# A change to a kernel

A Trainium2 kernel in raw Bass. Each change is traced through the code before it is run; then its result is given, and at the end why.

## The inputs

From the reference program:

~~~python
kernel_name = 'mk_xattn_ffn_d1_seqx_r4_9cdcb7'
~~~

The reference program's inputs, by name, type and shape:

~~~text
x: float32 [16, 128, 1024]
ctx_4096: float32 [16, 128, 1024]
L0_ffn_gate_codes: int32 [2752, 1024]
L0_ffn_gate_scales: float32 [2752, 16]
L0_ffn_up_codes: int32 [2752, 1024]
L0_ffn_up_scales: float32 [2752, 16]
L0_ffn_down_codes: int32 [1024, 2752]
L0_ffn_down_scales: float32 [1024, 43]
~~~

## The kernel

This version passes the check below. Parts that the changes do not touch are left out, as marked.

~~~python
from contextlib import ExitStack
import concourse.bass as bass
from concourse import mybir
F32 = mybir.dt.float32
F32R = mybir.dt.float32r
I32 = mybir.dt.int32
BF16 = mybir.dt.bfloat16
ALU = mybir.AluOpType
ACT = mybir.ActivationFunctionType
AX = mybir.AxisListType
P = 128
HEADS = 8
BLOCK = 64
EPS = 1e-5
WIDE = 512
XS = 4
LR = 4
LINES = [(0.30380716919898987, 1.1266502141952515), (0.1301555633544922, 0.12570476531982422),
         (0.09966795146465302, 0.014562471769750118), (0.09105003625154495, 0.0),
         (0.08134990185499191, -0.0017696022987365723), (0.09180294722318649, -0.02929653413593769),
         (0.12190717458724976, -0.16882604360580444), (0.2770431637763977, -1.2163453102111816)]
CENTRE = 7.0
class Batch:
    def __init__(self, p, j):
        self.n = p * XS + j
        self.xslot, self.xround = j % XS, p + j // XS
        self.slot, self.round = j % 2, p * (XS // 2) + j // 2
class Steps:
    def __init__(self, sem):
        self.sem, self.base, self.local = sem, 0, 0
    def mark(self, ins):
        ins.then_inc(self.sem, 1)
        self.local += 1
        return self.base + self.local
    def enter(self, p, per, first=0):
        start = self.base + self.local - first * per
        self.base, self.local, self.start, self.per = p * per + start, 0, start, per
    def leave(self, end):
        assert self.local == self.per, (self.local, self.per)
        self.base, self.local = self.start + end * self.per, 0
def wait(eng, sem, value):
    if not (isinstance(value, int) and value <= 0):
        eng.wait_ge(sem, value)
def xattn_ffn(nc, x, ctx, gu_codes, gu_scales, d_codes, d_scales, out):
    B, C, N = x.shape
    T = B * C
    GU = gu_codes.shape[0]
    KT = d_codes.shape[0]
    HT = N // P
    TB = T // WIDE
    TT = T // P
    HALF = P // 2
    QT = WIDE // P
    FULL = KT - 1
    ITEM = HT * P
    assert C == P and ITEM == N and GU == 2 * FULL + 1 and N == 2 * WIDE and T == TB * WIDE
    assert QT == XS and B % XS == 0 and B >= 2 * XS and FULL % 2 == 1 and TB == 4
    NI = GU + KT
    x1_dram = nc.dram_tensor("x1_scratch", (B, P, N), F32).ap()
    wd_dram = nc.dram_tensor("wd_scratch", (KT, P, N), F32).ap()
    inter_dram = nc.dram_tensor("inter_scratch", (TT, P, KT, P), F32).ap()
    with ExitStack() as st:
        def sb(name, shape, dt):
            return st.enter_context(nc.sbuf_tensor(name, shape, dt))
        def sem(name):
            return st.enter_context(nc.semaphore(name))
        with nc.sbuf_tensor("early1", [P, 2 * HT * T], F32) as early1, nc.sbuf_tensor("early2", [P, 8 * ITEM], F32) as early2:
            pass
        R1 = sb("R1", [P, 2 * HT * T], F32R)
        R2 = sb("R2", [P, 8 * ITEM], F32R)
        F = sb("F", [P, 15 * N], F32)
# ... lines 72 to 80 left out
        mv2 = sb("mv2", [P, 2], F32)
        credit = sb("credit", [P, 16], F32)
        veps = sb("veps", [P, 1], F32)
        veps2 = sb("veps2", [P, 1], F32)
        rstd = sb("rstd", [P, 1], F32)
        rstd2 = sb("rstd2", [P, 1], F32)
        nmr = sb("nmr", [P, 1], F32)
        nmr2 = sb("nmr2", [P, 1], F32)
        nkmax = sb("nkmax", [P, 1], F32)
        ksum = sb("ksum", [P, 1], F32)
        rksum = [sb(f"rksum{s}", [P, 1], F32) for s in range(2)]
        rden = sb("rden", [P, HT * HEADS], F32)
        kvs = sb("kvs", [P, P], F32)
        banks = [st.enter_context(nc.psum_tensor(f"bank{i}", [P, 2, WIDE], F32)) for i in range(4)]
        xh, xl = [R1[:, :].rearrange("p (b q t n) -> p b q t n", b=TB, q=2, t=HT)[:, :, q] for q in range(2)]
        wgu = R2[:, :].rearrange("p (s q g n) -> p s q g n", s=2, q=2, g=2)
        def f(i, n=1):
            return F[:, i * N:(i + n) * N]
        codes = [f(0).bitcast(I32), f(1).bitcast(I32)]
        scales = [f(2), f(3)]
        code7 = [f(4).bitcast(BF16)[:, s * N:(s + 1) * N] for s in range(2)]
        lines = [f(5 + i) for i in range(LR)]
        low, high = f(9), f(10)
        w = [f(11), f(12)]
        silu = [F[:, 13 * N + s * WIDE:13 * N + (s + 1) * WIDE] for s in range(2)]
        inter = [F[:, 14 * N + s * WIDE:14 * N + (s + 1) * WIDE] for s in range(2)]
        xs, cs = [f(13), f(9), f(0), f(12)], [f(14), f(1)]
        x1 = [f(2), f(3)]
        expq = [f(4), f(11)]
        expk, expkT, ctxT, rdenw, x2 = f(5), f(6), f(7), f(8), f(10)
        pCtxT, pAttn, pX2T = [banks[i][:, :, :].rearrange("p a n -> p (a n)") for i in (0, 2, 3)]
        pRdenT, pExpkT = pAttn, pCtxT
        pDen = banks[1][:, 0, 0:HT * HEADS]
        pKV = banks[1][:, 1, 0:P]
        SLICES = B // XS
        SL = N // SLICES
        assert 4 * N <= 2 * HT * WIDE and 7 * 2 * SL + SL <= 4 * ITEM
        at0 = 3 * 2 * HT * WIDE
        fcodes = early1[:, at0:at0 + 2 * N].bitcast(I32).rearrange("p (i n) -> p i n", i=2)
        fscales = early1[:, at0 + 2 * N:at0 + 4 * N].rearrange("p (i n) -> p i n", i=2)
        small = [early2[:, 4 * ITEM + i * 2 * SL:4 * ITEM + (i + 1) * 2 * SL].rearrange("p (i n) -> p i n", i=2) for i in range(7)]
        flines, flow, fhigh, fw = small[0:LR], small[LR], small[LR + 1], small[LR + 2]
        fcode7 = early2[:, 4 * ITEM + 14 * SL:4 * ITEM + 15 * SL].bitcast(BF16).rearrange("p (i n) -> p i n", i=2)
        HW = KT * WIDE
        IT = KT * P
        wdh, wdl = [R1[:, 0:2 * HW].rearrange("p (k q n) -> p k q n", k=KT, q=2)[:, :, q] for q in range(2)]
        WB = 2 * HT * WIDE // (2 * WIDE)
        ih = [R2[:, 0:IT], R1[:, 2 * HW:2 * HW + IT]]
        il = [R1[:, 2 * HW + IT:2 * HW + 2 * IT], R1[:, 2 * HW + 2 * IT:2 * HW + 3 * IT]]
        FS = 15
        rest = [IT, IT + WIDE, 5 * ITEM, 5 * ITEM + WIDE, 7 * ITEM, 7 * ITEM + WIDE, 4 * ITEM]
        stage = [F[:, k * WIDE:(k + 1) * WIDE] for k in range(FS)] + \
                [R2[:, a:a + WIDE].bitcast(F32) for a in rest]
        it = [F[:, FS * WIDE + s * IT:FS * WIDE + (s + 1) * IT] for s in range(2)]
        free = FS * WIDE + 2 * IT
        xo = [F[:, free + s * WIDE:free + (s + 1) * WIDE] for s in range(2)]
        yo = [F[:, free + (2 + s) * WIDE:free + (3 + s) * WIDE] for s in range(2)]
        assert 2 * HW + 3 * IT <= 2 * HT * T and IT + 2 * WIDE <= 4 * ITEM and FS + len(rest) == KT
        assert free >= 13 * N and free + 4 * WIDE <= 15 * N and IT <= 4 * ITEM
        GROUPS = [(0, 4), (4, 8), (8, 12), (12, FS), (FS, FS + 2), (FS + 2, FS + 4), (FS + 4, FS + 6), (FS + 6, KT)]
        consts_ready = sem("consts_ready")
        x_in = [sem(f"x_in{s}") for s in range(XS)]
        ctx_in = [sem(f"ctx_in{s}") for s in range(2)]
        x1_free = [sem(f"x1_free{s}") for s in range(2)]
        veps_ready, veps2_ready = sem("veps_ready"), sem("veps2_ready")
        mv_ready, rstd_ready, nmr_ready = sem("mv_ready"), sem("rstd_ready"), sem("nmr_ready")
        mv2_ready, rstd2_ready, nmr2_ready = sem("mv2_ready"), sem("rstd2_ready"), sem("nmr2_ready")
        kmax_ready, expq_ready, expk_ready = sem("kmax_ready"), sem("expq_ready"), sem("expk_ready")
        ctx_turned, ctxT_ready = sem("ctx_turned"), sem("ctxT_ready")
        expk_turned, expkT_ready = sem("expk_turned"), sem("expkT_ready")
        den_done, rden_ready, rdenw_ready = sem("den_done"), sem("rden_ready"), sem("rdenw_ready")
        rksum_ready, rden_turned = sem("rksum_ready"), sem("rden_turned")
        kv_done, kvs_ready, softq_ready = sem("kv_done"), sem("kvs_ready"), sem("softq_ready")
        attn_done, x1_ready, x2_ready = sem("attn_done"), sem("x1_ready"), sem("x2_ready")
        x2_turned, xh_ready, xl_ready = sem("x2_turned"), sem("xh_ready"), sem("xl_ready")
        fcodes_in, fscales_in, fcode7_ready = sem("fcodes_in"), sem("fscales_in"), sem("fcode7_ready")
        fline_ready, fmerged, fsum_ready = sem("fline_ready"), sem("fmerged"), sem("fsum_ready")
        fw_ready, fwh_ready, fwl_ready = sem("fw_ready"), sem("fwh_ready"), sem("fwl_ready")
        codes_in = [sem(f"codes_in{s}") for s in range(2)]
        scales_in = [sem(f"scales_in{s}") for s in range(2)]
        code7_ready, line_ready, lines_merged = sem("code7_ready"), sem("line_ready"), sem("lines_merged")
        w_ready, wh_ready, wl_ready = sem("w_ready"), sem("wh_ready"), sem("wl_ready")
        wd_stored = [sem(f"wd_stored{s}") for s in range(2)]
        gate_done, up_done, silu_ready = sem("gate_done"), sem("up_done"), sem("silu_ready")
        blocks_done = sem("blocks_done")
        up_copied = sem("up_copied")
        inter_stored = [sem(f"inter_stored{s}") for s in range(2)]
# ... lines 168 to 178 left out
        NCONST = 3
        LOOPS = B // XS - 1
        PAIRS = FULL // 2
        TILES = 2 * TT
        def batch(p, k, d):
            if isinstance(p, int) and not 0 <= p * XS + k - d < B:
                return None
            return Batch(p, k - d)
        def mixer(engine, turn, stages):
            for k in range(XS):
                turn(0, k)
            with engine.Fori(0, LOOPS) as p:
                for k in range(XS, 2 * XS):
                    turn(p, k)
            for k in range(XS, XS + stages - 1):
                turn(LOOPS, k)
        def tokens_of(v, b):
            cols = slice(b.xslot * P, (b.xslot + 1) * P)
            if isinstance(b.n, int):
                return v[:, b.xround, :, cols]
            return v[:, bass.ds(b.xround, 1), :, cols].rearrange("p o t n -> p (o t) n")
        def slice_at(p, k):
            g = p + k // XS
            return (None if isinstance(g, int) and g >= SLICES else g), k % XS
        def columns(v, g):
            return v[:, :, g * SL:(g + 1) * SL] if isinstance(g, int) else v[:, :, bass.ds(g * SL, SL)]
        block = st.enter_context(nc.Block())
        @block.sync
        def _(sp):
            def load_codes(slot, src):
                sp.dma_start(codes[slot], src).then_inc(codes_in[slot], 16)
            def load_scales(slot, src):
                sp.dma_start(scales[slot], src.unsqueeze(1).to_broadcast([2, BLOCK, ITEM])).then_inc(scales_in[slot], 16)
            def at(a, i):
                return a[i] if isinstance(i, int) else a[bass.ds(i, 1)].rearrange("o p n -> (o p) n")
            def load_item(n, slot, cod, scl, i):
                wait(sp, code7_ready, n - 1)
                load_codes(slot, at(cod, i))
                wait(sp, w_ready, n - 1)
                load_scales(slot, at(scl, i))
            def load_x(b):
                sp.dma_start(xs[b.xslot], at(x, b.n)).then_inc(x_in[b.xslot], 16)
            def load_ctx(b):
                sp.dma_start(cs[b.slot], at(ctx, b.n)).then_inc(ctx_in[b.slot], 16)
            def mixer_turn(p, k):
                b, old = batch(p, k, 0), batch(p, k, XS)
                if old:
                    sp.wait_ge(x1_ready, old.n + 1)
                if b and batch(p, k, 2):
                    load_x(b)
                    sp.wait_ge(ctx_turned, b.n - 1)
                    sp.wait_ge(expk_ready, b.n - 1)
                    load_ctx(b)
                if old:
                    sp.dma_start(at(x1_dram, old.n), x1[old.slot]).then_inc(x1_free[old.slot], 16)
# ... lines 234 to 238 left out
            for i in range(2):
                sp.dma_start(fscales[:, i, :], gu_scales[i].unsqueeze(1).to_broadcast([2, BLOCK, ITEM])).then_inc(fscales_in, 16)
            mixer(sp, mixer_turn, XS)
            load_codes(0, d_codes[0])
# ... lines 243 to 245 left out
            sp.wait_ge(x1_free[0], 16 + B // 2 * 16)
            sp.wait_ge(x2_ready, B - 1)
            load_scales(0, d_scales[0])
            mixer_turn(LOOPS, 2 * XS - 1)
            sp.wait_ge(x1_free[1], 16 + B // 2 * 16)
            sp.wait_ge(x2_ready, B)
            load_scales(1, gu_scales[2])
            def store_block(c, tb, rows=None):
                s = tb % 2
                sp.wait_ge(blocks_done, c * TB + tb + 1 + TB)
                if rows is None:
                    dst = inter_dram[tb * QT:(tb + 1) * QT, :, bass.ds(c, 1), :].rearrange("q p o n -> p (q o) n")
                    sp.dma_start(dst, inter[s].rearrange("p (q n) -> p q n", q=QT)).then_inc(inter_stored[s], 16)
                    return
                for a in range(2):
                    dst = inter_dram[tb * QT:(tb + 1) * QT, a * HALF:(a + 1) * HALF, c, :].rearrange("q p n -> p q n")
                    sp.dma_start(dst, inter[s][0:HALF, :].rearrange("p (q n) -> p q n", q=QT)).then_inc(inter_stored[s], 16)
            def store_wd(c, par):
                sp.wait_ge(w_ready, c * 3 + 3)
                sp.dma_start(at(wd_dram, c), w[par]).then_inc(wd_stored[par], 16)
# ... lines 266 to 277 left out
            def load_stage(half, g):
                a, b = GROUPS[g]
                src = wd_dram[a:b, :, half * WIDE:(half + 1) * WIDE].rearrange("k p n -> p k n")
                if a < FS:
                    dst = F[:, a * WIDE:b * WIDE].rearrange("p (k n) -> p k n", n=WIDE)
                else:
                    r = rest[a - FS]
                    dst = R2[:, r:r + (b - a) * WIDE].bitcast(F32).rearrange("p (k n) -> p k n", n=WIDE)
                sp.dma_start(dst, src).then_inc(stage_in[g], 16)
            def load_tile(t, slot, half, cols=(0, KT)):
                g = t + half * TT
                wait(sp, il_ready, g - 1)
                a, b = cols
                dst = it[slot][:, a * P:b * P].rearrange("p (k n) -> p k n", n=P)
                src = inter_dram[t] if isinstance(t, int) else \
                    inter_dram[bass.ds(t, 1)].rearrange("o p k n -> (o p) k n")
                sp.dma_start(dst, src[:, a:b, :]).then_inc(inter_in[slot], 16)
# ... lines 295 to 316 left out
            store_block(FULL, 1, HALF)
            sp.wait_ge(up_done, FULL * TB)
            load_stage(0, 4)
            load_stage(0, 5)
            store_block(FULL, 2, HALF)
            load_stage(0, 6)
            store_block(FULL, 3, HALF)
            sp.wait_ge(gate_done, TB * KT)
            load_stage(0, 7)
            for s in range(2):
# ... lines 327 to 330 left out
            def load_x1(t, slot, half):
                sp.dma_start(xo[slot], at(x1_dram, t)[:, half * WIDE:(half + 1) * WIDE]).then_inc(x1_in[slot], 16)
            def store_y(t, slot, half):
                sp.wait_ge(y_ready, t + half * TT + 1)
                sp.dma_start(at(out, t)[:, half * WIDE:(half + 1) * WIDE], yo[slot]).then_inc(y_stored[slot], 16)
            def tile_pair(q, half):
                for s in range(2):
                    t = q * 2 + s
                    load_tile(t, s, half)
                    store_y(t - 2, s, half)
                    load_x1(t, s, half)
# ... lines 342 to 358 left out
        def _(pool):
            own = Steps(pool_step)
            m = [own.mark(nc.gpsimd.memset(a, v)) for a, v in
                 ((ident[:, :], 0.0), (headmask[:, :], 1.0), (headsel[:, :], 1.0), (halfneg[:, :], -0.5), (one[:, :], 1.0), (eps[:, :], EPS))]
            pool.wait_ge(pool_step, m[-1])
            nc.gpsimd.affine_select(out=ident[:, :], in_=ident[:, :], compare_op=ALU.not_equal, fill=1.0, base=0,
                                    pattern=[[-1, P]], channel_multiplier=1).then_inc(consts_ready, 1)
            D = P // HEADS
            for a, cols in ((headmask[:, :].rearrange("p (h d) -> p h d", h=HEADS), D), (headsel[:, :].unsqueeze(2), 1)):
                k = own.mark(nc.gpsimd.affine_select(out=a, in_=a, compare_op=ALU.is_ge, fill=0.0, base=0,
                                                     pattern=[[-D, HEADS], [0, cols]], channel_multiplier=1))
                pool.wait_ge(pool_step, k)
                nc.gpsimd.affine_select(out=a, in_=a, compare_op=ALU.is_ge, fill=0.0, base=D - 1,
                                        pattern=[[D, HEADS], [0, cols]], channel_multiplier=-1).then_inc(consts_ready, 1)
            def inverse_root(mv_ready, n, dst, mid, src, mid_ready, ready):
                pool.wait_ge(mv_ready, n + 1)
                nc.gpsimd.tensor_tensor(mid, src, eps[:, :], ALU.add).then_inc(mid_ready, 1)
                pool.wait_ge(mid_ready, n + 1)
                nc.gpsimd.tensor_tensor(dst, mid, halfneg[:, :], ALU.pow).then_inc(ready, 1)
            def mixer_turn(p, k):
                a, b, c = batch(p, k, 0), batch(p, k, 3), batch(p, k, 1)
                g, j = slice_at(p, k)
                if a:
                    wait(pool, expq_ready, a.n)
                    inverse_root(mv_ready, a.n, rstd[:, :], veps[:, :], mv[:, 1:2], veps_ready, rstd_ready)
                if g is not None and j == XS - 1:
                    pool.wait_ge(fmerged, g * 6 + 6)
                    wait(pool, fwh_ready, g)
                    nc.gpsimd.tensor_tensor(fw, fhigh, flow, ALU.add).then_inc(fsum_ready, 1)
                if b:
                    wait(pool, x2_ready, b.n)
                    inverse_root(mv2_ready, b.n, rstd2[:, :], veps2[:, :], mv2[:, 1:2], veps2_ready, rstd2_ready)
                if g is not None and j == XS - 1:
                    pool.wait_ge(fscales_in, 32)
                    pool.wait_ge(fsum_ready, g + 1)
                    nc.gpsimd.tensor_tensor(fw, fw, columns(fscales, g), ALU.mult).then_inc(fw_ready, 1)
                if j == 0 and not (isinstance(p, int) and p * XS + k == 0):
                    h = p + k // XS - 1
                    pool.wait_ge(fwh_ready, h + 1)
                    nc.gpsimd.tensor_tensor(columns(wgu[:, 0, 1], h), fw, columns(wgu[:, 0, 0], h).bitcast(F32),
                                            ALU.subtract).then_inc(fwl_ready, 1)
                if c:
                    pool.wait_ge(rden_ready, c.n + 1)
                    wait(pool, rden_turned, c.n)
                    nc.gpsimd.tensor_tensor(rdenw.rearrange("p (t d) -> p t d", d=D),
                                            rden[:, :].unsqueeze(2).to_broadcast([P, HT * HEADS, D]),
                                            one[:, :].unsqueeze(2).to_broadcast([P, HT * HEADS, D]),
                                            ALU.mult).then_inc(rdenw_ready, 1)
            mixer(pool, mixer_turn, 4)
        def lines_of(act, n, s, middle=None):
            act.wait_ge(code7_ready, n + 1)
            for q in range(8):
                if q < LR:
                    wait(act, lines_merged, (n - 1) * 6 + [4, 4, 5, 6][q])
                else:
                    act.wait_ge(lines_merged, n * 6 + [1, 1, 2, 3][q - LR])
                slope, offset = LINES[q]
                nc.scalar.activation(lines[q % LR], code7[s], ACT.Copy, bias=offset, scale=slope).then_inc(line_ready, 1)
                if q == LR - 1 and middle:
                    middle()
        @block.scalar
        def _(act):
            def hi_of(n, s, c, g, par):
                act.wait_ge(w_ready, n + 1)
                wait(act, up_done, (c - 1) * TB)
                nc.scalar.activation(wgu[:, par, 0, g], w[s], ACT.Copy).then_inc(wh_ready, 1)
            def flines_of(g, qs):
                if 0 in qs:
                    act.wait_ge(fcodes_in, 16)
                    nc.scalar.activation(fcode7, columns(fcodes, g), ACT.Copy, bias=-CENTRE).then_inc(fcode7_ready, 1)
                act.wait_ge(fcode7_ready, g + 1)
                for q in qs:
                    wait(act, fmerged, (g - 1) * 6 + [4, 4, 5, 6][q] if q < LR else g * 6 + [1, 1, 2, 3][q - LR])
                    slope, offset = LINES[q]
                    nc.scalar.activation(flines[q % LR], fcode7, ACT.Copy, bias=offset, scale=slope).then_inc(fline_ready, 1)
            def mixer_turn(p, k):
                a, b, c = batch(p, k, 0), batch(p, k, 3), batch(p, k, 2)
                g, j = slice_at(p, k)
                if a:
                    act.wait_ge(nmr_ready, a.n + 1)
                    wait(act, attn_done, a.n - 1)
                    nc.scalar.activation(expq[a.slot], xs[a.xslot], ACT.Exp, bias=nmr[:, :], scale=rstd[:, :]).then_inc(expq_ready, 1)
                    act.wait_ge(kmax_ready, a.n + 1)
                    wait(act, expk_turned, a.n)
                    wait(act, rksum_ready, a.n)
                    nc.scalar.activation(expk, cs[a.slot], ACT.Exp, bias=nkmax[:, :], accum_out=ksum[:, :]).then_inc(expk_ready, 1)
                if g is not None and j == 0:
                    flines_of(g, range(LR))
                if g is not None and j == 1:
                    flines_of(g, range(LR, 8))
                if g is not None and j == XS - 1:
                    act.wait_ge(fw_ready, g + 1)
                    nc.scalar.activation(columns(wgu[:, 0, 0], g), fw, ACT.Copy).then_inc(fwh_ready, 1)
                if b:
                    act.wait_ge(x2_turned, b.n + 1)
                    nc.scalar.copy(tokens_of(xh, b), pX2T.rearrange("p (t n) -> p t n", t=HT)).then_inc(xh_ready, 1)
                if a:
                    act.wait_ge(ctx_turned, a.n + 1)
                    wait(act, kv_done, a.n)
                    nc.scalar.copy(ctxT, pCtxT).then_inc(ctxT_ready, 1)
                    act.wait_ge(expk_turned, a.n + 1)
                    nc.scalar.copy(expkT, pExpkT).then_inc(expkT_ready, 1)
                if c:
                    act.wait_ge(nmr2_ready, c.n + 1)
                    nc.scalar.activation(x2, x1[c.slot], ACT.Identity, bias=nmr2[:, :], scale=rstd2[:, :]).then_inc(x2_ready, 1)
            mixer(act, mixer_turn, 2)
            def silu_of(c, tb):
                act.wait_ge(gate_done, c * TB + tb + 1)
                act.wait_ge(blocks_done, c * TB + tb - 1 + TB)
                nc.scalar.activation(silu[tb % 2], banks[tb][:, 0, :], ACT.Silu).then_inc(silu_ready, 1)
            def chunk_pair(p, first=0):
                for j in range(2):
                    c = p * 2 + j
                    n = p * 6 + 2 + 3 * j
                    if j >= first:
                        lines_of(act, n, j)
                    silu_of(c, 0)
                    lines_of(act, n + 1, 1 - j)
                    silu_of(c, 1)
                    lines_of(act, n + 2, j, lambda: hi_of(n + 1, 1 - j, c + 1, 0, 1 - j))
                    hi_of(n + 2, j, c + 1, 1, 1 - j)
                    silu_of(c, 2)
                    silu_of(c, 3)
            def last_turns():
                mixer_turn(LOOPS, XS + 1)
                mixer_turn(LOOPS, XS + 2)
            act.wait_ge(kv_done, B)
            act.wait_ge(rden_turned, B)
            lines_of(act, 2, 0, last_turns)
            chunk_pair(0, 1)
            with act.Fori(1, PAIRS) as p:
                chunk_pair(p)
            c = FULL - 1
            lines_of(act, NI - 3, 0)
            silu_of(c, 0)
            lines_of(act, NI - 2, 1)
            hi_of(NI - 2, 1, FULL, 0, 1)
            silu_of(c, 1)
            lines_of(act, NI - 1, 0)
            silu_of(c, 2)
            silu_of(c, 3)
            def last_block(tb):
                s = tb % 2
                act.wait_ge(gate_done, FULL * TB + tb + 1)
                act.wait_ge(blocks_done, FULL * TB + tb - 1 + TB)
                nc.scalar.activation(silu[s][0:HALF, :], banks[tb][0:HALF, 0, :], ACT.Silu).then_inc(silu_ready, 1)
                act.wait_ge(inter_stored[s], 16 * (2 * FULL + 2 * (tb // 2)))
                nc.scalar.copy(inter[s][0:HALF, :], banks[tb][HALF:P, 0, :]).then_inc(up_copied, 1)
            def split_weights(half, a=0, b=KT):
                for k in range(a, b):
                    for g, (start, _) in enumerate(GROUPS):
                        if start == k:
                            act.wait_ge(stage_in[g], 16 * (half + 1))
                    if half:
                        act.wait_ge(down_step, KT * (TT - 1) + k + 1)
                    nc.scalar.copy(wdh[:, k, :], stage[k]).then_inc(wdh_ready, 1)
            def split_tile(g, slot, uses):
                act.wait_ge(inter_in[slot], uses)
                wait(act, down_step, (g - 1) * KT)
                nc.scalar.copy(ih[slot], it[slot]).then_inc(ih_ready, 1)
            last_block(0)
            split_weights(0, 0, WB // 2)
# ... lines 521 to 523 left out
            act.wait_ge(inter_in[0], 16)
            act.wait_ge(up_done, FULL * TB)
            nc.scalar.copy(ih[0][:, 0:FS * P], it[0][:, 0:FS * P]).then_inc(ih_first, 1)
            last_block(3)
            split_weights(0, WB + WB // 2, FS)
            act.wait_ge(inter_in[1], 16)
            nc.scalar.copy(ih[1][:, 0:FS * P], it[1][:, 0:FS * P]).then_inc(ih_first, 1)
            split_weights(0, FS, KT)
            for t in range(2):
                act.wait_ge(late_in[t], 16)
                nc.scalar.copy(ih[t][:, FS * P:], it[t][:, FS * P:]).then_inc(ih_ready, 1)
            for half in range(2):
                g0, u0 = half * TT, 16 * half * TT // 2
# ... lines 537 to 544 left out
        def _(dve):
            own = Steps(dve_step)
            def after(token):
                dve.wait_ge(dve_step, token)
            for i in range(TB):
                nc.vector.memset(credit[:, i:i + 1], 0.0).then_inc(blocks_done, 1)
            for s in range(2):
                nc.vector.memset(credit[:, TB + s:TB + s + 1], 0.0).then_inc(x1_free[s], 16)
            def centre(s, uses):
                dve.wait_ge(codes_in[s], uses)
                nc.vector.tensor_scalar(code7[s], codes[s], CENTRE, None, ALU.subtract).then_inc(code7_ready, 1)
            def merge(n, s, uses, middle=None, w_free=None):
                at = lambda q: lines[q % LR]
                vt = nc.vector
# ... lines 559 to 578 left out
            def lo_of(m, s, g, par):
                dve.wait_ge(wh_ready, m + 1)
                nc.vector.tensor_tensor(wgu[:, par, 1, g], w[s], wgu[:, par, 0, g].bitcast(F32), ALU.subtract).then_inc(wl_ready, 1)
            for i, (count, n) in enumerate(((code7_ready, 2), (line_ready, 16), (lines_merged, 12), (w_ready, 2), (wh_ready, 2),
                                            (wl_ready, 2), (codes_in[0], 16), (codes_in[1], 16), (scales_in[0], 16), (scales_in[1], 16))):
                nc.vector.memset(credit[:, TB + 2 + i:TB + 3 + i], 0.0).then_inc(count, n)
            def stats(src, bn_, mv_, ready):
                for i in range(2):
                    nc.vector.bn_stats(bn_[:, i, :], src[:, i * WIDE:(i + 1) * WIDE])
                dve.drain()
                nc.vector.bn_aggr(mv_[:, :], bn_[:, :, :].rearrange("p a n -> p (a n)")).then_inc(ready, 1)
            def fmerge(g, j, i):
                if g is None or j not in (1, 2):
                    return
                dst, op = (flow, ALU.min) if j == 1 else (fhigh, ALU.max)
                dve.wait_ge(fline_ready, g * 8 + (j - 1) * LR + i + 2)
                if i == 0:
                    wait(dve, fsum_ready, g)
                    m = nc.vector.scalar_tensor_tensor(dst, flines[0], 0.0, flines[1], op, op)
                else:
                    dve.wait_ge(fmerged, g * 6 + (j - 1) * 3 + i)
                    m = nc.vector.tensor_tensor(dst, dst, flines[i + 1], op)
                m.then_inc(fmerged, 1)
            def mixer_turn(p, k):
                a, b, c, d, e = [batch(p, k, i) for i in range(5)]
                g, j = slice_at(p, k)
                if a:
                    dve.wait_ge(x_in[a.xslot], (a.xround + 1) * 16)
                    stats(xs[a.xslot], bn, mv, mv_ready)
                if d:
                    dve.wait_ge(attn_done, d.n + 1)
                    dve.wait_ge(x1_free[d.slot], (d.round + 1) * 16)
                    nc.vector.tensor_tensor(x1[d.slot], xs[d.xslot], pAttn, ALU.add).then_inc(x1_ready, 1)
                    dve.wait_ge(x1_ready, d.n + 1)
                    stats(x1[d.slot], bn2, mv2, mv2_ready)
                if a:
                    dve.wait_ge(rstd_ready, a.n + 1)
                    nc.vector.scalar_tensor_tensor(nmr[:, :], mv[:, 0:1], -1.0, rstd[:, :], ALU.mult, ALU.mult).then_inc(nmr_ready, 1)
                if c:
                    dve.wait_ge(kv_done, c.n + 1)
                    dve.wait_ge(rksum_ready, c.n + 1)
                    nc.vector.scalar_tensor_tensor(kvs[:, :], pKV, rksum[c.slot][:, :], headmask[:, :], ALU.mult, ALU.mult).then_inc(kvs_ready, 1)
                if b:
                    dve.wait_ge(expk_ready, b.n + 1)
                    nc.vector.reciprocal(rksum[b.slot][:, :], ksum[:, :]).then_inc(rksum_ready, 1)
                if c:
                    dve.wait_ge(rden_turned, c.n + 1)
                    nc.vector.tensor_tensor(expq[c.slot], expq[c.slot], pRdenT, ALU.mult).then_inc(softq_ready, 1)
                fmerge(g, j, 0)
                if a:
                    dve.wait_ge(ctx_in[a.slot], (a.round + 1) * 16)
                    nc.vector.tensor_reduce(nkmax[:, :], cs[a.slot], AX.X, ALU.max, negate=True).then_inc(kmax_ready, 1)
                if d:
                    dve.wait_ge(rstd2_ready, d.n + 1)
                    nc.vector.scalar_tensor_tensor(nmr2[:, :], mv2[:, 0:1], -1.0, rstd2[:, :], ALU.mult, ALU.mult).then_inc(nmr2_ready, 1)
                fmerge(g, j, 1)
                if e:
                    dve.wait_ge(xh_ready, e.n + 1)
                    h, l = (tokens_of(v, e) for v in (xh, xl))
                    nc.vector.tensor_tensor(l, pX2T.rearrange("p (t n) -> p t n", t=HT), h.bitcast(F32), ALU.subtract).then_inc(xl_ready, 1)
                if b:
                    dve.wait_ge(den_done, b.n + 1)
                    nc.vector.reciprocal(rden[:, :], pDen).then_inc(rden_ready, 1)
                fmerge(g, j, 2)
            dve.wait_ge(consts_ready, NCONST)
            mixer(dve, mixer_turn, 3)
            def block_out(c, tb):
                dve.wait_ge(silu_ready, c * TB + tb + 1)
                dve.wait_ge(up_done, c * TB + tb + 1)
                wait(dve, inter_stored[tb % 2], c * 32 + 16 * (tb // 2))
                nc.vector.tensor_tensor(inter[tb % 2], silu[tb % 2], banks[tb][:, 1, :], ALU.mult).then_inc(blocks_done, 1)
            centre(0, 32)
            mixer_turn(LOOPS, XS + 2)
            def chunk_pair(p):
                for j in range(2):
                    c = p * 2 + j
                    n = p * 6 + 2 + 3 * j
                    def uses(i):
                        return p * 48 + 16 * ((2 + 3 * j + i) // 2 + 1)
                    def after_low():
                        if isinstance(n, int) and n == 2:
                            mixer_turn(LOOPS, XS + 3)
                        centre(1 - j, uses(1))
                    def after_low_3():
                        dve.wait_ge(w_ready, n + 2)
                        lo_of(c * 2 + 2, 1 - j, 0, 1 - j)
                        centre(1 - j, uses(3))
                    merge(n, j, uses(0), after_low)
                    block_out(c, 0)
                    merge(n + 1, 1 - j, uses(1), lambda: centre(j, uses(2)))
                    block_out(c, 1)
                    merge(n + 2, j, uses(2), after_low_3, (wd_stored[j], p * 16 + 16))
                    dve.wait_ge(w_ready, n + 3)
                    lo_of(c * 2 + 3, j, 1, 1 - j)
                    block_out(c, 2)
                    block_out(c, 3)
# ... lines 675 to 680 left out
            def loads(n):
                return 16 * (n // 2 + 1)
# ... lines 683 to 691 left out
            def last_block(tb):
                s = tb % 2
                dve.wait_ge(silu_ready, FULL * TB + tb + 1)
                dve.wait_ge(up_copied, tb + 1)
                nc.vector.tensor_tensor(inter[s][0:HALF, :], inter[s][0:HALF, :], silu[s][0:HALF, :], ALU.mult).then_inc(blocks_done, 1)
            def split_weights(half, a=0, b=KT):
                for k in range(a, b):
                    dve.wait_ge(wdh_ready, half * KT + k + 1)
                    nc.vector.tensor_tensor(wdl[:, k, :], stage[k], wdh[:, k, :].bitcast(F32), ALU.subtract).then_inc(wdl_ready, 1)
            def lo_of_tile(slot, a=0, b=FULL):
                cols = slice(a * P, b * P)
                return nc.vector.tensor_tensor(il[slot][:, cols], it[slot][:, cols], ih[slot].bitcast(F32)[:, cols], ALU.subtract)
            def lo_last(slot):
                h = ih[slot].bitcast(F32)
                nc.vector.tensor_tensor(ih[slot][HALF:P, FULL * P:], it[slot][HALF:P, FULL * P:], h[HALF:P, FULL * P:],
                                        ALU.subtract).then_inc(il_ready, 1)
            def split_tile(g, slot):
                dve.wait_ge(ih_ready, g + 1)
                lo_of_tile(slot)
                lo_last(slot)
            def tile_out(g, slot, uses):
                dve.wait_ge(down_step, (g + 1) * KT)
                dve.wait_ge(x1_in[slot], uses)
                wait(dve, y_stored[slot], uses - 16)
                nc.vector.tensor_tensor(yo[slot], xo[slot], banks[slot][:, 0, :], ALU.add).then_inc(y_ready, 1)
            for tb, (a, b) in enumerate(((0, WB // 2), (WB // 2, WB + WB // 2), (0, 0), (WB + WB // 2, FS))):
                last_block(tb)
# ... lines 719 to 747 left out
        def _(pe):
            def turn_tiles(dst, src):
                for t in range(HT):
                    i = pe.transpose(dst[:, t * P:(t + 1) * P], src[:, t * P:(t + 1) * P], ident[:, :])
                return i
            def mixer_turn(p, k):
                a, b, c = [batch(p, k, i) for i in range(3)]
                if a:
                    pe.wait_ge(ctx_in[a.slot], (a.round + 1) * 16)
                    wait(pe, expkT_ready, a.n)
                    turn_tiles(pCtxT, cs[a.slot]).then_inc(ctx_turned, 1)
                if b:
                    pe.wait_ge(rdenw_ready, b.n + 1)
                    wait(pe, x1_ready, b.n)
                    turn_tiles(pRdenT, rdenw).then_inc(rden_turned, 1)
                if a:
                    pe.wait_ge(expq_ready, a.n + 1)
                    wait(pe, rden_ready, a.n)
                    for t in range(HT):
                        i = pe.matmul(pDen[:, t * HEADS:(t + 1) * HEADS], expq[a.slot][:, t * P:(t + 1) * P], headsel[:, :],
                                      start=True, stop=True)
                    i.then_inc(den_done, 1)
                    pe.wait_ge(expk_ready, a.n + 1)
                    pe.wait_ge(ctxT_ready, a.n + 1)
                    turn_tiles(pExpkT, expk).then_inc(expk_turned, 1)
                if b:
                    pe.wait_ge(kvs_ready, b.n + 1)
                    pe.wait_ge(softq_ready, b.n + 1)
                    for h in range(2):
                        i = pe.matmul(pAttn[:, h * WIDE:(h + 1) * WIDE], kvs[:, :], expq[b.slot][:, h * WIDE:(h + 1) * WIDE],
                                      start=True, stop=True)
                    i.then_inc(attn_done, 1)
                if a:
                    pe.wait_ge(expkT_ready, a.n + 1)
                    wait(pe, kvs_ready, a.n)
                    for t in range(HT):
                        i = pe.matmul(pKV, expkT[:, t * P:(t + 1) * P], ctxT[:, t * P:(t + 1) * P],
                                      start=(t == 0), stop=(t == HT - 1))
                    i.then_inc(kv_done, 1)
                if c:
                    pe.wait_ge(x2_ready, c.n + 1)
                    wait(pe, xl_ready, c.n)
                    turn_tiles(pX2T, x2).then_inc(x2_turned, 1)
            pe.wait_ge(consts_ready, NCONST)
            mixer(pe, mixer_turn, 2)
            def products(dst, par, g, tb):
                for t in range(HT):
                    hi, lo = (wgu[:, par, q, g, t * P:(t + 1) * P] for q in range(2))
                    pe.matmul(dst, hi, xh[:, tb, t, :], start=(t == 0), stop=False)
                    pe.matmul(dst, hi, xl[:, tb, t, :], start=False, stop=False)
                    i = pe.matmul(dst, lo, xh[:, tb, t, :], start=False, stop=(t == HT - 1))
                return i
            def gate(c, par, tb):
                pe.wait_ge(blocks_done, c * TB + tb + 1)
                if tb == 0:
                    pe.wait_ge(wl_ready, c * 2 + 1)
                products(banks[tb][:, 0, :], par, 0, tb).then_inc(gate_done, 1)
            def up(c, par, tb):
                if tb == 0:
                    pe.wait_ge(wl_ready, c * 2 + 2)
                products(banks[tb][:, 1, :], par, 1, tb).then_inc(up_done, 1)
            def chunk(c, par, first=0):
                for tb in range(first, TB):
                    gate(c, par, tb)
                    up(c, par, tb)
            pe.wait_ge(xl_ready, QT)
            pe.wait_ge(expkT_ready, B)
            pe.wait_ge(fwl_ready, SLICES)
            gate(0, 0, 0)
            mixer_turn(LOOPS, XS + 1)
            up(0, 0, 0)
            pe.wait_ge(rden_ready, B)
            pe.wait_ge(kvs_ready, B)
            pe.wait_ge(x1_ready, B)
            pe.wait_ge(xl_ready, B)
            chunk(0, 0, 1)
            with pe.Fori(0, PAIRS) as p:
                for j in range(2):
                    chunk(p * 2 + (1 + j), 1 - j)
            for tb in range(TB):
                pe.wait_ge(blocks_done, FULL * TB + tb + 1)
                pe.wait_ge(wl_ready, GU)
                products(banks[tb][:, 0, :], 1, 0, tb).then_inc(gate_done, 1)
            def tile(g, slot, half, first=False, k0=0):
                pe.wait_ge(il_ready, g + 1)
                wait(pe, y_ready, g - 1)
                dst = banks[slot][:, 0, :]
                for k in range(k0, KT):
# ... lines 836 to 846 left out
            def first_part(t):
                dst, h, l = banks[t][:, 0, :], ih[t], il[t]
                pe.wait_ge(blocks_done, FULL * TB + TB + t + 1)
                pe.wait_ge(ih_first, t + 1)
                for k in range(FS):
                    if t == 0:
                        pe.wait_ge(wdl_ready, k + 1)
                    pe.matmul(dst, h[:, k * P:(k + 1) * P], wdh[:, k, :], start=(k == 0), stop=False)
                    pe.matmul(dst, h[:, k * P:(k + 1) * P], wdl[:, k, :], start=False, stop=False)
                pe.wait_ge(il_first, t + 1)
                for k in range(FS):
                    pe.matmul(dst, l[:, k * P:(k + 1) * P], wdh[:, k, :], start=False, stop=False)
# ... lines 859 to 870 left out
def kernel(x, ctx_4096, L0_ffn_gate_codes, L0_ffn_gate_scales, L0_ffn_up_codes, L0_ffn_up_scales,
# ... lines 872 to 876 left out
    I, H = L0_ffn_gate_codes.shape
    full, half = I // P, I % P
    def turned(codes, scales, a, b):
        c = np.asarray(codes)[a:b].T.reshape(H // P, P, b - a).transpose(1, 0, 2)
        s = np.asarray(scales)[a:b].T.reshape(H // P, 2, b - a).transpose(1, 0, 2)
        return c, s
# ... lines 883 to 899 left out
    for name, a in arrays.items():
        ins[f"in_{name}"] = np.ascontiguousarray(a)
        args.append(nc.dram_tensor(f"in_{name}", a.shape, mybir.dt.from_np(a.dtype), kind="ExternalInput").ap())
    out = nc.dram_tensor("out_y", x.shape, F32, kind="ExternalOutput").ap()
# ... lines 904 to 907 left out
~~~

## The check

Each version is built for the chip and then run in the instruction-level simulator with its race detector on. The run must end, and the outputs must be finite and agree with the reference within bounds. A version can fail by a data race, a semaphore race, a deadlock, NaN or inf, wrong values, a read of memory that it has not written, or a refusal by the build. The simulator fills memory that was never written with NaN and refuses most reads of bytes that still belong to an earlier tile. The race detector takes semaphore waits and drains, with what follows from them, as order. Queue order serves between TensorE's matmuls and transposes, except in the row-tile case below; on another engine it does not order a compute instruction's write after an earlier compute instruction's read, whatever the distance. It also counts as data races, when nothing orders them, two engines on one PSUM bank and 32-partition quadrant, reads included; two matmuls from different row tiles of one tiling mode into one bank and quadrant; and two Pool instructions in which different Q7 cores both read or both write the same 16 partitions, the cores being counted from each operand's start partition. A wait on an engine's compute instruction covers its earlier compute instructions. Most reads of SBUF or PSUM bytes last written under another tensor's name are refused, padding included.

## Change 1, to the kernel above

~~~diff
--- before.py
+++ after.py
@@ -114,13 +114,16 @@
         pKV = banks[1][:, 1, 0:P]
         SLICES = B // XS
         SL = N // SLICES
-        assert 4 * N <= 2 * HT * WIDE and 7 * 2 * SL + SL <= 4 * ITEM
-        at0 = 3 * 2 * HT * WIDE
+        at0, at1 = 3 * 2 * HT * WIDE, 4 * ITEM
+        assert 4 * N + 13 * SL <= 2 * HT * WIDE and 2 * SL + N <= 4 * ITEM
         fcodes = early1[:, at0:at0 + 2 * N].bitcast(I32).rearrange("p (i n) -> p i n", i=2)
         fscales = early1[:, at0 + 2 * N:at0 + 4 * N].rearrange("p (i n) -> p i n", i=2)
-        small = [early2[:, 4 * ITEM + i * 2 * SL:4 * ITEM + (i + 1) * 2 * SL].rearrange("p (i n) -> p i n", i=2) for i in range(7)]
-        flines, flow, fhigh, fw = small[0:LR], small[LR], small[LR + 1], small[LR + 2]
-        fcode7 = early2[:, 4 * ITEM + 14 * SL:4 * ITEM + 15 * SL].bitcast(BF16).rearrange("p (i n) -> p i n", i=2)
+        small = [early1[:, at0 + 4 * N + i * 2 * SL:at0 + 4 * N + (i + 1) * 2 * SL].rearrange("p (i n) -> p i n", i=2)
+                 for i in range(LR + 2)]
+        flines, flow, fhigh = small[0:LR], small[LR], small[LR + 1]
+        fcode7 = early1[:, at0 + 4 * N + 12 * SL:at0 + 4 * N + 13 * SL].bitcast(BF16).rearrange("p (i n) -> p i n", i=2)
+        fw = early2[:, at1:at1 + 2 * SL].rearrange("p (i n) -> p i n", i=2)
+        xf = early2[:, at1 + 2 * SL:at1 + 2 * SL + N].rearrange("p (t n) -> p t n", t=HT)
         HW = KT * WIDE
         IT = KT * P
         wdh, wdl = [R1[:, 0:2 * HW].rearrange("p (k q n) -> p k q n", k=KT, q=2)[:, :, q] for q in range(2)]
@@ -152,7 +155,7 @@
         rksum_ready, rden_turned = sem("rksum_ready"), sem("rden_turned")
         kv_done, kvs_ready, softq_ready = sem("kv_done"), sem("kvs_ready"), sem("softq_ready")
         attn_done, x1_ready, x2_ready = sem("attn_done"), sem("x1_ready"), sem("x2_ready")
-        x2_turned, xh_ready, xl_ready = sem("x2_turned"), sem("xh_ready"), sem("xl_ready")
+        x2_turned, xf_ready, xl_ready = sem("x2_turned"), sem("xf_ready"), sem("xl_ready")
         fcodes_in, fscales_in, fcode7_ready = sem("fcodes_in"), sem("fscales_in"), sem("fcode7_ready")
         fline_ready, fmerged, fsum_ready = sem("fline_ready"), sem("fmerged"), sem("fsum_ready")
         fw_ready, fwh_ready, fwl_ready = sem("fw_ready"), sem("fwh_ready"), sem("fwl_ready")
@@ -376,7 +379,7 @@
                 pool.wait_ge(mid_ready, n + 1)
                 nc.gpsimd.tensor_tensor(dst, mid, halfneg[:, :], ALU.pow).then_inc(ready, 1)
             def mixer_turn(p, k):
-                a, b, c = batch(p, k, 0), batch(p, k, 3), batch(p, k, 1)
+                a, b, c, e = [batch(p, k, d) for d in (0, 3, 1, 4)]
                 g, j = slice_at(p, k)
                 if a:
                     wait(pool, expq_ready, a.n)
@@ -385,18 +388,21 @@
                     pool.wait_ge(fmerged, g * 6 + 6)
                     wait(pool, fwh_ready, g)
                     nc.gpsimd.tensor_tensor(fw, fhigh, flow, ALU.add).then_inc(fsum_ready, 1)
-                if b:
-                    wait(pool, x2_ready, b.n)
-                    inverse_root(mv2_ready, b.n, rstd2[:, :], veps2[:, :], mv2[:, 1:2], veps2_ready, rstd2_ready)
-                if g is not None and j == XS - 1:
                     pool.wait_ge(fscales_in, 32)
                     pool.wait_ge(fsum_ready, g + 1)
                     nc.gpsimd.tensor_tensor(fw, fw, columns(fscales, g), ALU.mult).then_inc(fw_ready, 1)
-                if j == 0 and not (isinstance(p, int) and p * XS + k == 0):
+                if j == 0 and not (isinstance(p, int) and p * XS + k in (0, B + XS)):
                     h = p + k // XS - 1
                     pool.wait_ge(fwh_ready, h + 1)
                     nc.gpsimd.tensor_tensor(columns(wgu[:, 0, 1], h), fw, columns(wgu[:, 0, 0], h).bitcast(F32),
                                             ALU.subtract).then_inc(fwl_ready, 1)
+                if b:
+                    wait(pool, x2_ready, b.n)
+                    inverse_root(mv2_ready, b.n, rstd2[:, :], veps2[:, :], mv2[:, 1:2], veps2_ready, rstd2_ready)
+                if e:
+                    pool.wait_ge(xf_ready, e.n + 1)
+                    nc.gpsimd.tensor_tensor(tokens_of(xl, e), xf, tokens_of(xh, e).bitcast(F32),
+                                            ALU.subtract).then_inc(xl_ready, 1)
                 if c:
                     pool.wait_ge(rden_ready, c.n + 1)
                     wait(pool, rden_turned, c.n)
@@ -404,7 +410,7 @@
                                             rden[:, :].unsqueeze(2).to_broadcast([P, HT * HEADS, D]),
                                             one[:, :].unsqueeze(2).to_broadcast([P, HT * HEADS, D]),
                                             ALU.mult).then_inc(rdenw_ready, 1)
-            mixer(pool, mixer_turn, 4)
+            mixer(pool, mixer_turn, 5)
         def lines_of(act, n, s, middle=None):
             act.wait_ge(code7_ready, n + 1)
             for q in range(8):
@@ -451,7 +457,10 @@
                     nc.scalar.activation(columns(wgu[:, 0, 0], g), fw, ACT.Copy).then_inc(fwh_ready, 1)
                 if b:
                     act.wait_ge(x2_turned, b.n + 1)
-                    nc.scalar.copy(tokens_of(xh, b), pX2T.rearrange("p (t n) -> p t n", t=HT)).then_inc(xh_ready, 1)
+                    turned = pX2T.rearrange("p (t n) -> p t n", t=HT)
+                    nc.scalar.copy(tokens_of(xh, b), turned)
+                    wait(act, xl_ready, b.n)
+                    nc.scalar.copy(xf, turned).then_inc(xf_ready, 1)
                 if a:
                     act.wait_ge(ctx_turned, a.n + 1)
                     wait(act, kv_done, a.n)
@@ -485,6 +494,7 @@
             act.wait_ge(kv_done, B)
             act.wait_ge(rden_turned, B)
             lines_of(act, 2, 0, last_turns)
+            act.wait_ge(xl_ready, B)
             chunk_pair(0, 1)
             with act.Fori(1, PAIRS) as p:
                 chunk_pair(p)
@@ -600,7 +610,7 @@
                     m = nc.vector.tensor_tensor(dst, dst, flines[i + 1], op)
                 m.then_inc(fmerged, 1)
             def mixer_turn(p, k):
-                a, b, c, d, e = [batch(p, k, i) for i in range(5)]
+                a, b, c, d = [batch(p, k, i) for i in range(4)]
                 g, j = slice_at(p, k)
                 if a:
                     dve.wait_ge(x_in[a.xslot], (a.xround + 1) * 16)
@@ -632,10 +642,6 @@
                     dve.wait_ge(rstd2_ready, d.n + 1)
                     nc.vector.scalar_tensor_tensor(nmr2[:, :], mv2[:, 0:1], -1.0, rstd2[:, :], ALU.mult, ALU.mult).then_inc(nmr2_ready, 1)
                 fmerge(g, j, 1)
-                if e:
-                    dve.wait_ge(xh_ready, e.n + 1)
-                    h, l = (tokens_of(v, e) for v in (xh, xl))
-                    nc.vector.tensor_tensor(l, pX2T.rearrange("p (t n) -> p t n", t=HT), h.bitcast(F32), ALU.subtract).then_inc(xl_ready, 1)
                 if b:
                     dve.wait_ge(den_done, b.n + 1)
                     nc.vector.reciprocal(rden[:, :], pDen).then_inc(rden_ready, 1)
@@ -657,7 +663,7 @@
                         return p * 48 + 16 * ((2 + 3 * j + i) // 2 + 1)
                     def after_low():
                         if isinstance(n, int) and n == 2:
-                            mixer_turn(LOOPS, XS + 3)
+                            dve.wait_ge(x2_turned, B)
                         centre(1 - j, uses(1))
                     def after_low_3():
                         dve.wait_ge(w_ready, n + 2)
@@ -786,7 +792,7 @@
                     i.then_inc(kv_done, 1)
                 if c:
                     pe.wait_ge(x2_ready, c.n + 1)
-                    wait(pe, xl_ready, c.n)
+                    wait(pe, xf_ready, c.n)
                     turn_tiles(pX2T, x2).then_inc(x2_turned, 1)
             pe.wait_ge(consts_ready, NCONST)
             mixer(pe, mixer_turn, 2)
@@ -819,6 +825,7 @@
             pe.wait_ge(rden_ready, B)
             pe.wait_ge(kvs_ready, B)
             pe.wait_ge(x1_ready, B)
+            pe.wait_ge(xf_ready, B)
             pe.wait_ge(xl_ready, B)
             chunk(0, 0, 1)
             with pe.Fori(0, PAIRS) as p:
~~~

### Trace

1. Hunks in order.
- H1: `flines`, `flow`, `fhigh`, `fcode7` move from `early2` to `early1`; `fw` moves to `early2[at1:at1+2*SL]`; new `xf`, N floats of `early2` behind it.
- H2: `xh_ready` becomes `xf_ready`.
- H3 to H5, Pool: batch `e` (lag 4); ops reordered; `fwl` guard also excludes turn `B + XS`; new subtract `xl = xf - xh` increments `xl_ready`; `mixer` stages 4 to 5.
- H6, ACT: two copies out of `pX2T` (`banks[3]`), `wait(act, xl_ready, b.n)` between them, the second increments `xf_ready`.
- H7, ACT: `act.wait_ge(xl_ready, B)` before `chunk_pair(0, 1)`.
- H8, H9, DVE: batch `e` and its subtract go, with the `xh_ready` wait.
- H10, DVE: `mixer_turn(LOOPS, XS + 3)` becomes `wait_ge(x2_turned, B)`.
- H11, H12, PE: `xf_ready` guards `pX2T`; added wait before `chunk(0, 0, 1)`.

2. Numbers. N = 1024, HT = 8, TB = 4, T = 2048, B = 16, SLICES = 4, SL = 256, LOOPS = 3. `FS + len(rest) == KT` gives KT = 22, FULL = 21. `at0` = 24576, `at1` = 4096. The new assert holds: 4096 + 3328 = 7424 <= 8192, and 512 + 1024 <= 4096. No tensor is added, one semaphore is renamed.

3. Aliases. `early1` and `early2` are freed at `pass`, and `R1`, `R2` of equal size follow; the offsets (`at0` is block 3, `at1` is parity 1) treat them as the same bytes. Block 3 of `R1`: `xh[:,3]` is floats 24576 to 28672, `xl[:,3]` is 28672 to 32768. `fcodes` is 24576 to 26624 and `fscales` 26624 to 28672, both under `xh[:,3]`. New: `small` is 28672 to 31744 and `fcode7` 31744 to 32000, under `xl[:,3]`. In `early2`, `fw` is 4096 to 4608, under `wgu[:,1,0,0]` (4096 to 5120); `xf` is 4608 to 5632, under the upper half of that and the lower half of `wgu[:,1,0,1]` (5120 to 6144).

4. Can `xl[:,3]` be written while the small buffers are live? Block 3 holds batches 12 to 15. Slice 3 is worked in turns 12 to 15. Pool writes `xl` for batch 12 in turn 16 (lag 4), after `pool.wait_ge(xf_ready, 13)`. ACT increments that in its turn 15 (lag 3), after `flines_of(3, ...)` in turns 12 and 13 and after the `fwh` copy in turn 15, which waited `fw_ready >= 4`. That count comes from Pool's multiply, which covers the earlier add reading `fhigh` and `flow`, which waited `fmerged >= 24`, covering DVE's reads of `flines`. ACT's reads of `fcode7` precede the `xf_ready` instruction. Every `early1` access under `xl[:,3]` is therefore behind that one wait.

5. `xh[:,3]` over `fcodes` and `fscales`: ACT copies batch 12 in turn 15 after `act.wait_ge(fw_ready, 4)`. That covers Pool's last `fscales` read and, through `fmerged` and `fline_ready`, ACT's own `fcodes` read. Pool reads `xh` and `xl` readers on PE use the name `R1`, under which all four batches of each block are written.

6. `xf` traffic. Writer: ACT, under `early2`, before any read. Batch 0: `wait(act, xl_ready, 0)` is skipped, `xf_ready` becomes 1; Pool turn 4 waits 1, gives `xl_ready` 1. Batch 7: ACT waits `xl_ready >= 7` (Pool has read batch 6), Pool waits 8. Batch 15: ACT waits 15, Pool waits 16. The first copy into `xh` has no increment, but the check counts a wait on the later copy as covering it. Pool's operands are all SBUF from partition 0; the Trainium skill ("GPSIMD Engine Reference") bars it only from PSUM, and `xf` removes that read. It warns that consecutive Pool instructions are no barrier; the neighbours (`rstd2` pow, `rdenw`) share no bytes with the subtract.

7. Pool turns. `range(XS, XS + 4)` with `mixer(.., 4)` gave k = 4, 5, 6 and now k = 4 to 7, turns 16 to 19. Turn 19: `e` = `batch(3, 7, 4)` = 15, so `xl_ready` reaches 16. The guarded `j == 0` branch runs at turns 4, 8, 12, 16, so `fwl_ready` reaches 4 = SLICES; turn 20 is never run and the extra guard is idle. In turn 19 `g` = 4 is None, so no `fw` op runs.

8. Deadlock in the loop? ACT turn t needs Pool turn t's `xl` (batch t-4). Ahead of it in Pool turn t: `expq_ready >= t` (ACT turn t-1), `mv_ready` (head of DVE turn t), `fmerged` (DVE turn t-1 or earlier), `fwh_ready` (earlier ACT turn), `x2_ready >= t-3` (ACT turn t-2), `mv2_ready >= t-2` (DVE turn t, needing `attn_done` from PE turn t-2 and a store from SP turn t-1), `xf_ready >= t-3` (ACT turn t-1). None needs the tail of ACT turn t. PE turn t waits `xf_ready >= t-2`, given by ACT turn t, which needs `x2_turned >= t-2` from PE turn t-1 and the Pool chain above. The dependencies all point backwards.

9. Tail. ACT `last_turns` runs turns 17 and 18 after lines 0 to 3 of item 2. Turn 17 gives `xf_ready` 15 and `x2_ready` 16; PE turn 17 (after `gate(0,0,0)`, needing `xl_ready >= 4`, `fwl_ready >= 4`) gives `x2_turned` 16. DVE's new wait in `after_low` needs only that; SP's `load_scales(0)` needs `x2_ready >= 15`, given in ACT turn 16. The inside of `merge` is left out. ACT turn 18 gives `xf_ready` 16, Pool gives `xl_ready` 16, and H7 passes.

10. Waits lost on DVE. `xh_ready >= 16` implied that PE had read `x2` = `f(10)` = `high` before `merge` rewrites it; `x2_turned >= 16` at the same spot keeps that. It also put ACT's `x1[1]` read before; PE's turn 17 waited `x2_ready >= 16`, so that still follows.

11. `wgu[:,1]` over `fw` and `xf`. First write: `hi_of(3, 0.., c+1 = 1, g = 0, par = 1)` on ACT inside `chunk_pair(0, 1)`, after H7. `xl_ready >= 16` is Pool's turn 19 instruction and covers its last `xf` read and its turn 16 `fw` read; ACT's own `fw` read is covered through `fwh_ready`. ACT rewrites 4096 to 6144 whole under `R2` before DVE and PE read them. `lo_of` now lands on bytes with no early user.

12. `banks[3]`. Only PE writes and ACT reads in the mixer. The transpose for batch n waits `xf_ready >= n`, covering both copies of batch n-1. `chunk(0, 0, 1)` reaches `banks[3]` after `xf_ready >= 16`. The values match the old ones, since `xf` is a float32 copy of `pX2T`.

13. Weighing. No unordered access, cycle or miscount was found in the printed lines. The riskiest new access is Pool's write of `xl[:,3]` over `flines`, `flow`, `fhigh`, `fcode7`, closed by `pool.wait_ge(xf_ready, e.n + 1)`; next is `hi_of` over `xf`, closed by `act.wait_ge(xl_ready, B)`. The residual risk lies in the omitted `merge`. The forecast is a pass.

Verdict before the run: it passes the check (chance of passing: 77 in 100).

### Result

The version passed the check.

## Why change 1 passed

A near version read memory that it had not written, or went out of bounds:

~~~text
RuntimeError: Attempt to read data for sbuf tensor R1 (id: 8) accessed memory that's potentially conflicting with
  - early1 (line 67, 
~~~

From that version to this one (the hunks that bear on the fault; one other is left out):

~~~diff
--- before.py
+++ after.py
@@ -94,6 +94,4 @@
         banks = [st.enter_context(nc.psum_tensor(f"bank{i}", [P, 2, WIDE], F32)) for i in range(4)]
         xh, xl = [R1[:, :].rearrange("p (b q t n) -> p b q t n", b=TB, q=2, t=HT)[:, :, q] for q in range(2)]
-        early_tokens = early1[:, :].rearrange("p (b q t n) -> p b q t n", b=TB, q=2, t=HT)
-        mh, mf = early_tokens[:, :, 0], early_tokens[:, :, 1]
         wgu = R2[:, :].rearrange("p (s q g n) -> p s q g n", s=2, q=2, g=2)
         def f(i, n=1):
@@ -117,11 +115,14 @@
         SLICES = B // XS
         SL = N // SLICES
-        assert 4 * N <= 2 * HT * WIDE and 7 * 2 * SL + SL <= 4 * ITEM
-        at0 = 3 * 2 * HT * WIDE
+        at0, at1 = 3 * 2 * HT * WIDE, 4 * ITEM
+        assert 4 * N + 13 * SL <= 2 * HT * WIDE and 2 * SL + N <= 4 * ITEM
         fcodes = early1[:, at0:at0 + 2 * N].bitcast(I32).rearrange("p (i n) -> p i n", i=2)
         fscales = early1[:, at0 + 2 * N:at0 + 4 * N].rearrange("p (i n) -> p i n", i=2)
-        small = [early2[:, 4 * ITEM + i * 2 * SL:4 * ITEM + (i + 1) * 2 * SL].rearrange("p (i n) -> p i n", i=2) for i in range(7)]
-        flines, flow, fhigh, fw = small[0:LR], small[LR], small[LR + 1], small[LR + 2]
-        fcode7 = early2[:, 4 * ITEM + 14 * SL:4 * ITEM + 15 * SL].bitcast(BF16).rearrange("p (i n) -> p i n", i=2)
+        small = [early1[:, at0 + 4 * N + i * 2 * SL:at0 + 4 * N + (i + 1) * 2 * SL].rearrange("p (i n) -> p i n", i=2)
+                 for i in range(LR + 2)]
+        flines, flow, fhigh = small[0:LR], small[LR], small[LR + 1]
+        fcode7 = early1[:, at0 + 4 * N + 12 * SL:at0 + 4 * N + 13 * SL].bitcast(BF16).rearrange("p (i n) -> p i n", i=2)
+        fw = early2[:, at1:at1 + 2 * SL].rearrange("p (i n) -> p i n", i=2)
+        xf = early2[:, at1 + 2 * SL:at1 + 2 * SL + N].rearrange("p (t n) -> p t n", t=HT)
         HW = KT * WIDE
         IT = KT * P
@@ -401,5 +402,5 @@
                 if e:
                     pool.wait_ge(xf_ready, e.n + 1)
-                    nc.gpsimd.tensor_tensor(tokens_of(mf, e).bitcast(F32R), tokens_of(mf, e), tokens_of(mh, e),
+                    nc.gpsimd.tensor_tensor(tokens_of(xl, e), xf, tokens_of(xh, e).bitcast(F32),
                                             ALU.subtract).then_inc(xl_ready, 1)
                 if c:
@@ -458,6 +459,7 @@
                     act.wait_ge(x2_turned, b.n + 1)
                     turned = pX2T.rearrange("p (t n) -> p t n", t=HT)
-                    nc.scalar.copy(tokens_of(mh, b).bitcast(F32R), turned)
-                    nc.scalar.copy(tokens_of(mf, b), turned).then_inc(xf_ready, 1)
+                    nc.scalar.copy(tokens_of(xh, b), turned)
+                    wait(act, xl_ready, b.n)
+                    nc.scalar.copy(xf, turned).then_inc(xf_ready, 1)
                 if a:
                     act.wait_ge(ctx_turned, a.n + 1)
~~~

The weak point is the tensor name on the token halves. `products` reads `xh` and `xl`, views of `R1`, and the check refuses most reads of bytes last written under another tensor's name. That rule comes from the check's description and the message, not from a skill page.

The near version wrote both halves through `mh` and `mf`, views of `early1`, and subtracted in place there. Its message names a read of `R1` conflicting with `early1`. The refused read is likely the first matmul of `gate(0, 0, 0)`; the message names no instruction.

Here ACT writes `tokens_of(xh, b)` and Pool writes `tokens_of(xl, e)`, both under `R1`. The full-precision copy goes to `xf`, floats 4608 to 5632 of `early2`, written and read under that one name. All batches share `xf`, so `wait(act, xl_ready, b.n)` holds each refill until Pool has read the previous batch; removing it was not run.

The `early1` views that remain (`fcodes`, `fscales`, `small`, `fcode7`) lie in block 3, floats 24576 to 32000. Batches 12 to 15 overwrite that block under `R1` before PE reads it. For `xl` that write follows `pool.wait_ge(xf_ready, e.n + 1)`. The simulator's pass settles nothing about the chip.

The trace in hindsight. Step 5 decided it: `xh` and `xl` are written and read under `R1`. Steps 4, 6 and 11 closed the ordering.

False details, none decisive:
- Step 6, neighbours "share no bytes": in turn 19 the preceding Pool instruction is turn 18's subtract, which also reads `xf`; `xf_ready >= 16` follows `xl_ready >= 15` and orders them.
- Step 7, "`range(XS, XS + 4)` with `mixer(.., 4)`": four stages give `range(XS, XS + 3)`.
- Step 11, "`hi_of(3, 0..`": `1 - j` is 1, so `hi_of(3, 1, 1, 0, 1)`.

Step 3 inferred the aliasing; the message confirms it for `early1` and `R1`. Steps 9 and 10 rested on the left-out `merge`; the pass settles that for the simulator.

To carry over. When a change moves a write onto another view of aliased SBUF tensors such as `early1` and `R1`, check that the last writer before each read uses the tensor name the reader uses. Where one staging buffer like `xf` serves every batch, find the wait that holds each refill behind the previous read.
